# A change to a kernel

A Trainium2 kernel in raw Bass. Each change is traced through the code before it is run; then its result is given, and at the end why.

## The inputs

From the reference program:

~~~python
kernel_name = 'mk_decoder_preln_d1_seqx_r4_1e4f9d'
~~~

The reference program's inputs, by name, type and shape:

~~~text
x: float32 [2, 512, 1024]
ctx_4096: float32 [2, 1024, 1024]
L0_attn_q_codes: int32 [1024, 4096]
L0_attn_q_scales: float32 [8, 4096]
L0_attn_k_codes: int32 [1024, 1024]
L0_attn_k_scales: float32 [8, 1024]
L0_attn_v_codes: int32 [1024, 1024]
L0_attn_v_scales: float32 [8, 1024]
L0_attn_o_codes: int32 [4096, 1024]
L0_attn_o_scales: float32 [32, 1024]
L0_xattn_x1_scale: float32 [1]
L0_xattn_x1_zp: float32 [1]
L0_xattn_x2_scale: float32 [1]
L0_xattn_x2_zp: float32 [1]
L0_ffn_weight: float32 [1024, 1024]
~~~

## The kernel

This version passes the check below. Parts that the changes do not touch are left out, as marked.

~~~python
from contextlib import ExitStack
import numpy as np
import concourse.bass as bass
from concourse import mybir
ALU = mybir.AluOpType
ACT = mybir.ActivationFunctionType
AX_X = mybir.AxisListType.X
F32 = mybir.dt.float32
F16 = mybir.dt.float16
BF16 = mybir.dt.bfloat16
I32 = mybir.dt.int32
P = 128
B, S, D = 2, 512, 1024
NH, NKV, HD, GS = 32, 8, 128, 128
# ... lines 15 to 17 left out
KB = D // P
# ... lines 19 to 39 left out
SLOTS = B * RF
# ... lines 41 to 45 left out
Q_AHEAD = 2
K_TILES = B * NKV
# ... lines 48 to 57 left out
V_CUT_AT = {x: (8 + 2 * x, 9 + 2 * x) for x in range(4)}
Q_CUT_AT = {x: x - 8 for x in range(8, 8 + FIRST_PIECES)}
ABS_FROM = 3
ABS_AT = {x: (2 * (x - ABS_FROM), 2 * (x - ABS_FROM) + 1) for x in range(ABS_FROM, ABS_FROM + KB)}
# ... lines 62 to 64 left out
O_LAG = 3
O_BACK = UNITS * O_LAG
# ... lines 67 to 118 left out
def build(nc, x_in, ctx_in, codes, scales, q_scales, q_scalars, ffn_w, rope_cos, rope_sin, ident_in, mask_in, out):
    with ExitStack() as ctx:
# ... lines 121 to 138 left out
        sin_t = sb("sin_t", [P, S], F32)
# ... lines 140 to 198 left out
        def k_sum_of(m, j):
            return prob[:, j * S:(j + 1) * S] if m % 2 == 0 else x_acc[:, 6, j * S:(j + 1) * S]
        def k_part(m, l):
            return k_sb[:, m % NKV, l, m // NKV * S:(m // NKV + 1) * S]
        late_swap, late_rot = (x_acc[:, 7, j * S:(j + 1) * S] for j in range(2))
# ... lines 204 to 256 left out
        k_joined = sem("k_joined")
        k_swapped = sem("k_swapped")
        k_cosed = sem("k_cosed")
        k_sined = sem("k_sined")
        k_summed = sem("k_summed")
# ... lines 262 to 364 left out
        def known(n):
            return isinstance(n, int)
# ... lines 367 to 378 left out
        def _(sp):
# ... lines 380 to 470 left out
            def body(g, with_ctx=False):
                for i in range(SLOTS):
                    p = g * SLOTS + i
                    next_pieces(g, i)
                    if known(p):
                        if p == 0:
                            sp.wait_ge(v_done, V_TILES)
                            sp.wait_ge(k_done, KB * K_TILES)
# ... lines 479 to 496 left out
        def _(pe):
# ... lines 498 to 551 left out
            def q_part(g, i, kbs):
                h, b = divmod(i, B)
                p = g * SLOTS + i
                if kbs[0] == 0:
                    pe.wait_ge(piece_done, g * SLOTS + (2 * h + 2))
                    if known(p) and p == 0:
                        pe.wait_ge(h_ready, 2 * TT)
                    elif known(p) and p == 1:
                        pe.wait_ge(o_table_ready, 1)
                    elif known(p) and p <= FIRST_PIECES:
                        pe.wait_ge(q_summed, (1, 1, 3)[p - 2])
                    else:
                        pe.wait_ge(q_summed, p)
                for kb in kbs:
                    mm = three_products(q_bank(p), lambda l: w_a[:, l, (h % RING * KB + kb) * P:(h % RING * KB + kb + 1) * P],
                                        lambda l: hT[:, l, kb, b * S:(b + 1) * S], kb == 0, kb == KB - 1)
                if kbs[-1] == KB - 1:
                    mm.then_inc(q_done, 1)
            pe.wait_ge(const_landed, 16 * 2)
            turn_h(0)
            turn_k_rows()
            for t in range(1, TB):
                turn_h(t)
            for kb in range(KB):
                k_group(0, kb)
            for t in range(3):
                for kb in range(KB):
                    v_group(t, kb)
                turn_h(TB + t)
            for kb in range(KB):
                k_group(1, kb)
            for kb in range(KB):
                v_group(3, kb)
            turn_h(TT - 1)
            for x, (kind, n) in enumerate(PAIRS):
                if x == TABLE_AT:
                    turn_scales()
                for kb in range(KB):
                    k_group(K_ALONE + x, kb)
                    if kind == "V":
                        v_group(n, kb)
                    else:
                        q_part(0, n, range(kb, kb + 1))
            def scores(p, i, g, u):
                b, r = i % B, score_bank(i, u)
                if u == 0:
                    if known(p) and p == 0:
# ... lines 599 to 605 stand in the diff
                    pe.wait_ge(exp_done, p * 3 + (u - 1))
                for qb, off in SCORE_UNITS[u]:
                    w = (qb + 1) * P
                    o = score_ps[:, r, off:off + w]
                    q = [q_sb[:, l, qb * P:(qb + 1) * P] for l in range(2)]
                    k = [k_sb[:, bass.ds(g, 1), l, b * S:b * S + w].rearrange("p a t -> p (a t)") for l in range(2)]
                    pe.matmul(o, q[0], k[0], start=True, stop=False)
                    pe.matmul(o, q[0], k[1], start=False, stop=False)
                    mm = pe.matmul(o, q[1], k[0], start=False, stop=True)
                mm.then_inc(s_done[u], 1)
            def weigh(p, i, g):
                b = i % B
                pe.wait_ge(prob_turned, p * TURNED + TURNED)
                if known(p) and p == 0:
                    pe.wait_ge(v_ready, V_TILES)
                else:
                    pe.wait_ge(ao_ready, p)
                order = [(0, 0, 0), (0, 0, 1)] + [(kb, l, m) for kb in range(1, TB) for l, m in ((0, 0), (0, 1), (1, 0))]
                for kb, l, m in order + [(0, 1, 0)]:
                    at = kb + kb * TURN_STEP
                    mm = pe.matmul(pv_ps[:, kb * P:S],
                                   v_sb[:, bass.ds(g, 1), l, b * TB + kb, :].rearrange("p a d -> p (a d)"),
                                   probT[:, m, at:kb + (TB - 1) * TURN_STEP + 1:TURN_STEP, :],
                                   start=(kb, l, m) == (0, 0, 0), stop=(kb, l, m) == (0, 1, 0))
                mm.then_inc(pv_done, 1)
            def o_unit(p, i, k):
                h, cb = unit_of(i, k)
                o = o_banks[k % 2]
                if k == 0:
                    pe.wait_ge(o_codes_done, p - 2)
                    if cb == 0:
                        pe.wait_ge(ao_ready, p - 1)
                if known(p) and p == O_LAG and k < 2:
                    pe.wait_ge(*((v_ready, V_TILES), (q_summed, FIRST_PIECES))[k])
                else:
                    pe.wait_ge(o_added, p * UNITS + (k - O_BACK - 1))
                for b in range(B):
                    for l in range(2):
                        mm = pe.matmul(o[:, b, :], o_codes[:, h % RING, cb * P:(cb + 1) * P],
                                       ao[:, h % 2, l, b * S:(b + 1) * S], start=l == 0, stop=l == 1)
                mm.then_inc(o_done, 1)
            def slot(g, i):
                p = g * SLOTS + i
                prev = (g, i - 1) if i else (g - 1, SLOTS - 1)
                ahead = (g, i + Q_AHEAD) if i < SLOTS - Q_AHEAD else (g + 1, i + Q_AHEAD - SLOTS)
                has_prev = not (known(p) and p == 0)
                has_ahead = not (known(p) and p >= N_SLOTS - Q_AHEAD)
                has_o = not (known(p) and p < O_LAG)
                if known(p) and p == N_SLOTS - 1:
                    scores(p, i, g, 0)
                    o_unit(p - 1, prev[1], 3)
                    scores(p, i, g, 1)
                    o_unit(p, i, 0)
                    o_unit(p, i, 1)
                    scores(p, i, g, 2)
                    column_sums(0, 0)
                    o_unit(p, i, 2)
                    o_unit(p, i, 3)
# ... lines 664 to 669 stand in the diff
                    o_unit(p - 1, prev[1], 3)
                scores(p, i, g, 1)
                if has_o:
                    o_unit(p, i, 0)
                if has_ahead:
                    q_part(*ahead, range(0, 1))
                scores(p, i, g, 2)
                if has_ahead:
                    q_part(*ahead, range(1, 3))
                if has_o:
                    o_unit(p, i, 1)
                if has_ahead:
                    q_part(*ahead, range(3, KB))
                if has_o:
                    o_unit(p, i, 2)
                if has_prev:
                    weigh(p - 1, prev[1], prev[0])
            def two_units(b, k):
                n = TWO_FROM + b * UNITS + k
                if b == 0 and k % 2 == 0:
                    pe.wait_ge(o_codes_done, N_SLOTS - 1 + k // 2)
                if k == 0:
                    pe.wait_ge(ao_ready, (NH - 1) * B + b + 1)
                if b and k < 2:
                    pe.wait_ge(y_copied, k + 2)
                else:
                    pe.wait_ge(o_added, n - 1)
                for x in range(2):
                    for l in range(2):
                        mm = pe.matmul(o_banks[n % 2][:, x, :],
                                       o_codes[:, (NH - 1) % RING, (2 * k + x) * P:(2 * k + x + 1) * P],
                                       ao[:, (NH - 1) % 2, l, b * S:(b + 1) * S], start=l == 0, stop=l == 1)
                mm.then_inc(o_done, 1)
            def column_sums(b, h):
                if (b, h) == (0, 0):
                    pe.wait_ge(scal_ready, 1)
                    pe.wait_ge(ctx_free, 2 * B * KB + 1)
                pe.wait_ge(*[(q_summed, N_SLOTS), (exp_done, 3 * N_SLOTS - 1), (exp_done, 3 * N_SLOTS), (cc_ready, 1)]
                           [b * NB + h])
                for k in range(KB):
                    mm = pe.matmul(col_ps(b, h), ones_b[:, :], i2_tile(b * KB + k)[:, h * S:(h + 1) * S],
                                   start=(k == 0), stop=(k == KB - 1))
                mm.then_inc(col_summed, 1)
# ... lines 713 to 784 left out
            weigh(N_SLOTS - 1, SLOTS - 1, NKV - 1)
# ... lines 786 to 797 left out
                if 0 < t < TT - 1:
                    cross(t + 1)
                dense(t)
        @block.scalar
        def _(act):
            act.dma_start(ident[:, :], ident_in).then_inc(const_landed, 16)
            act.dma_start(swapped[:, 0:P], mask_in).then_inc(const_landed, 16)
            n_root = [0]
            def next_roots(k, c0=0):
                n_root[0] += 1
                act.wait_ge(var_ready, n_root[0])
                act.activation(root[:, 1, c0:c0 + k], root[:, 0, c0:c0 + k], ACT.Sqrt).then_inc(root_ready, 1)
            def piece(n, r, region, up, free):
                w, col = region
                act.wait_ge(piece_scaled, n + 1)
                act.wait_ge(*free)
                act.activation(w[:, 0, col:col + PIECE], stage_s[:, r, :], ACT.Copy, scale=up)\
                    .then_inc(piece_hi, 1)
            def swap(src, done):
                act.activation(swapped[0:64, :], src[64:128, :], ACT.Copy)
                act.activation(swapped[64:128, :], src[0:64, :], ACT.Copy).then_inc(done, 1)
            def h_part(t):
                for u in range(2):
                    act.wait_ge(h_turned, 2 * t + u + 1)
                    act.activation(hT[:, 0, 4 * u:4 * u + 4, t * P:(t + 1) * P],
                                   h_bank(t)[:, u, :].rearrange("p (k t) -> p k t", k=4), ACT.Copy, scale=H_UP)\
                        .then_inc(h_hi, 1)
            def v_scales(m):
                act.wait_ge(v_landed[m % V_STAGES], 32 * (m // V_STAGES + 1))
                act.activation(v_scaled_in(m), v_scaled_in(m), ACT.Copy, scale=W_UP).then_inc(v_up, 1)
            def v_upper(m):
                act.wait_ge(v_scaled, m + 1)
                act.activation(v_piece(m, 0), v_scaled_in(m), ACT.Copy).then_inc(v_hi, 1)
            def k_evict(m, kb):
                act.wait_ge(k_done, m * KB + kb + 1)
                if m >= 2:
                    act.wait_ge(*((k_cosed, k_joined)[kb], m - 1))
                act.activation(k_sum_of(m, kb), k_bank(m * KB + kb), ACT.Copy, scale=k_scale_of(m, kb))\
                    .then_inc(k_first, 1)
            def k_swap(m):
                act.wait_ge(k_joined, m + 1)
                if m:
                    act.wait_ge(k_summed, m)
# ... lines 841 to 851 stand in the diff
            def k_upper(m):
                act.wait_ge(k_summed, m + 1)
                if m % NKV == NKV // 2:
                    act.wait_ge(v_scaled, 2 * V_STAGES)
                act.activation(k_part(m, 0), rot[:, :], ACT.Copy).then_inc(k_hi, 1)
            def v_evict(i):
                act.wait_ge(v_done, i + 1)
                act.activation(v_part(i, 0), proj_ps[:, i % 2, :].rearrange("p (h d) -> p h d", h=RF), ACT.Copy,
                               scale=1.0 / (H_UP * W_UP)).then_inc(v_hi_done, 1)
            def q_swap(p):
                act.wait_ge(q_done, p + 1)
                if known(p) and p < Q_AHEAD:
                    act.wait_ge(k_summed, K_TILES - 2 + p)
                if not (known(p) and p == 0):
                    act.wait_ge(q_summed, p)
                swap(q_bank(p), q_swapped)
            def q_hi(p):
                act.wait_ge(q_summed, p + 1)
                if not (known(p) and p == 0):
                    act.wait_ge(s_done[2], p)
                act.activation(q_sb[:, 0, :], rot[:, :], ACT.Copy).then_inc(q_hi_done, 1)
            def exps(p, i, u):
                act.wait_ge(max_ready, p * 3 + (u + 1))
                if u < len(TURN_PARTS) and not (known(p) and p == 0):
                    act.wait_ge(prob_lo[u], p)
                for qb, off in SCORE_UNITS[u]:
                    w, c = (qb + 1) * P, SCORE_COL[qb]
                    ins = act.activation(prob[:, SCORE_AT[qb]:SCORE_AT[qb] + w],
                                         score_ps[:, score_bank(i, u), off:off + w], ACT.Exp,
                                         bias=neg_max[:, c:c + 1], scale=-1.0, accum_out=row_sum[:, c:c + 1])
                ins.then_inc(exp_done, 1)
            def o_cut(p, i):
                h, b = divmod(i, B)
                act.wait_ge(o_landed[i % 2], p * 8 + (16 - 8 * (i % 2)))
                if known(p) and p == 0:
                    act.wait_ge(v_done, V_TILES)
                if not (known(p) and p < RING * B):
                    act.wait_ge(o_done, p * UNITS - O_BACK)
                act.activation(o_codes[:, h % RING, b * PIECE:(b + 1) * PIECE], stage_o[:, i % 2, :], ACT.Copy,
                               bias=-CODE_ZERO).then_inc(o_codes_done, 1)
            def q_cut(p, i):
                free = (q_done, p + (RING - i % B))
                piece(p + FIRST_PIECES, i % 2, q_region(i), Q_UP, free)
            def prob_split(p, part):
                act.wait_ge(norm_done, p * 2 + (part + 1))
                if part == 0 and not (known(p) and p == 0):
                    act.wait_ge(prob_turned, p * TURNED)
                for at, to, w in prob_runs(part):
                    ins = act.activation(prob16[:, 0, to:to + w], prob[:, at:at + w], ACT.Copy)
                ins.then_inc(prob_hi[part], 1)
            def ao_part(p, i):
                h, b = divmod(i, B)
                act.wait_ge(pv_done, p + 1)
                if not (known(p) and p < 2 * B):
                    act.wait_ge(o_done, p * UNITS + (-UNITS * b - CB))
                act.activation(ao[:, h % 2, 0, b * S:(b + 1) * S], pv_ps, ACT.Copy, scale=O_UP / P_UP)\
                    .then_inc(ao_hi, 1)
            def abs_load(a):
                t, h = divmod(a, 2)
                act.dma_start(abs_in[h], wf_rows[t][:, h * S:(h + 1) * S]).then_inc(abs_landed[h], 16)
            def abs_part(a):
                t, h = divmod(a, 2)
                act.wait_ge(abs_landed[h], 16 * t + 16)
                act.activation(abs_in[h], abs_in[h], ACT.Abs, scale=1.0 / D,
                               accum_out=wf_mean[:, h, t:t + 1]).then_inc(abs_done, 1)
                act.wait_ge(abs_done, a + 1)
                if a + 2 < 2 * KB:
                    abs_load(a + 2)
            def wf_sign(u):
                raw, diff = wf_place(u)
                act.wait_ge(wf_clipped, u + 1)
                if u >= 2:
                    act.wait_ge(wf_split, u)
                act.activation(diff, raw, ACT.Sign).then_inc(wf_signed, 1)
            def wf_upper(u):
                act.wait_ge(wf_added, u + 1)
                if u >= 1:
                    act.wait_ge(wf_turned, 2 * 16 * u)
                act.activation(wf_halves[:, 0, :], wf_place(u)[1], ACT.Copy, scale=F_UP).then_inc(wf_hi, 1)
            def slot(g, i, with_ctx=False):
                p = g * SLOTS + i
                has_prev = not (known(p) and p == 0)
                has_next = not (known(p) and p >= N_SLOTS - 1)
                has_ahead = not (known(p) and p >= N_SLOTS - Q_AHEAD)
                has_piece = not (known(p) and p + FIRST_PIECES >= N_CUT)
                if with_ctx:
                    q, dst = ctx_half(g, i)
# ... lines 939 to 948 stand in the diff
                exps(p, i, 1)
                if known(p) and wf_late(p) is not None:
                    wf_upper(wf_late(p))
                if with_ctx:
                    act.wait_ge(ctx_landed, q * 16 + 16)
                    act.activation(ctx_raw[:, :], ctx_raw[:, :], ACT.Identity, scale=scal[:, 5:6],
                                   bias=scal[:, 3:4]).then_inc(ctx_scaled, 1)
# ... lines 956 to 961 stand in the diff
                if with_ctx:
                    act.wait_ge(ctx_clipped, q + 1)
                    act.activation(ctx_raw[:, :], ctx_raw[:, :], ACT.Copy, bias=ROUND).then_inc(ctx_rounded, 1)
                if has_ahead:
                    q_swap(p + Q_AHEAD)
                if known(p) and p == N_SLOTS - 1:
                    prob_split(p, 1)
                    o_cut(p, i)
                    column_part(0, 0)
                    ao_part(p - 1, i - 1)
                    return
                if has_prev:
                    ao_part(p - 1, (i - 1) % SLOTS)
                prob_split(p, 1)
                o_cut(p, i)
                if with_ctx:
                    act.wait_ge(ctx_rounded, q + 1)
                    act.activation(dst, ctx_raw[:, :], ACT.Copy, bias=-(ROUND + Q_MID)).then_inc(ctx_free, 1)
            def q_first(n):
                heads = (n // B + 1) * 2
                piece(n, n % 2, q_region(n), Q_UP, (k_done, KB * (NKV + heads)))
            next_roots(2, 0)
            act.dma_start(cos_t[:, :], rope_cos).then_inc(rope_landed, 16)
            act.dma_start(sin_t[:, :], rope_sin).then_inc(rope_landed, 16)
            act.dma_start(scal[:, 0:4], q_scalars.broadcast_to([P, 4])).then_inc(scal_landed, 16)
            next_roots(2, 2)
            h_part(0)
            v_scales(0)
            h_part(1)
            v_scales(1)
            v_upper(0)
            h_part(2)
            v_scales(2)
            v_upper(1)
            h_part(3)
            v_scales(3)
            v_upper(2)
            k_evict(0, 0)
            k_evict(0, 1)
            v_scales(4)
            v_upper(3)
            v_scales(5)
# ... lines 1004 to 1024 left out
            for x, (kind, n) in enumerate(PAIRS):
                m = K_ALONE + x
                cut, ahead = V_CUT_AT.get(x, ()), ABS_AT.get(x, ())
# ... lines 1028 to 1045 left out
                for a in ahead[:1]:
# ... lines 1047 to 1049 left out
                for a in ahead[1:]:
# ... lines 1051 to 1068 left out
            def y_copy(t):
                act.wait_ge(y_turned, t + 1)
                act.activation(x1_rows(t), o_banks[t % 2][:, :, :].rearrange("p h (k t) -> p (h k) t", t=P), ACT.Copy)\
                    .then_inc(y_copied, 1)
            def x1_round(t):
                act.wait_ge(x1_clipped, t - 1)
                act.activation(xn[t % 2], xn[t % 2], ACT.Copy, bias=ROUND).then_inc(x1_rounded, 1)
# ... lines 1076 to 1079 left out
            def x1_sum(t):
# ... lines 1081 to 1088 left out
                act.activation(i1[:, t % 2, :], xn[t % 2], ACT.Copy, bias=0.0 if t < 2 else -(ROUND + Q_MID),
                               accum_out=sums[:, 4 + t % 2:5 + t % 2]).then_inc(i1_ready, 1)
            def o_scale(k):
                n = TWO_FROM + UNITS + k
                act.wait_ge(o_done, n + 1)
                for x in range(2):
                    cb = 2 * k + x
                    ins = act.activation(late_unit(k)[:, x, :], o_banks[n % 2][:, x, :], ACT.Copy,
                                         scale=o_now[:, (NH - 1) % 2, cb:cb + 1])
                ins.then_inc(o_scaled, 1)
            def i1_T_part(t):
# ... lines 1100 to 1102 left out
                act.activation(i1_T[:, t % 2, :, :].rearrange("p k t -> p (k t)"),
                               q_ps.bitcast(BF16), ACT.Copy).then_inc(i1T_ready, 1)
            def h3_part(t):
                for u in range(2):
                    act.wait_ge(h3_turned, 2 * t + u + 1)
                    act.activation(h3_T[:, t % 2, 0, 4 * u:4 * u + 4, :],
                                   out_ps[:, u, :].rearrange("p (k t) -> p k t", k=4), ACT.Copy, scale=H_UP)\
# ... lines 1110 to 1152 left out
        def _(pool):
            def sine(swap_done, n, done):
                pool.wait_ge(swap_done, n + 1)
                pool.tensor_tensor(swapped[:, :], swapped[:, :], sin_t[:, :], ALU.mult).then_inc(done, 1)
            def norm(qb):
                at, w, col = SCORE_AT[qb], (qb + 1) * P, SCORE_COL[qb]
                return pool.tensor_scalar(prob[:, at:at + w], prob[:, at:at + w], row_inv[:, col:col + 1], P_UP,
                                          ALU.mult, ALU.mult)
            def prob_rest(p, part):
                pool.wait_ge(prob_hi[part], p + 1)
                for at, to, w in prob_runs(part):
                    ins = pool.tensor_tensor(prob16[:, 1, to:to + w], prob[:, at:at + w], prob16[:, 0, to:to + w],
                                             ALU.subtract)
                ins.then_inc(prob_lo[part], 1)
            def q_lo(p):
                pool.wait_ge(q_hi_done, p + 1)
                pool.tensor_tensor(q_sb[:, 1, :], rot[:, :], q_sb[:, 0, :], ALU.subtract).then_inc(q_ready, 1)
            def k_convert(m):
                pool.wait_ge(k_landed[m % 2], 16 * (m // 2 + 1))
                pool.tensor_scalar(k_codes(m // 2, m % 2 * 4, PIECE), stage_c[:, m % 2, :], -CODE_ZERO, 1.0,
                                   ALU.add, ALU.mult).then_inc(k_cut, 1)
            def v_lower(m):
                pool.wait_ge(v_hi, m + 1)
                pool.tensor_tensor(v_piece(m, 1), v_scaled_in(m), v_piece(m, 0), ALU.subtract).then_inc(v_cut, 1)
            def k_join(m):
                pool.wait_ge(k_rest, (m + 1) * K_BY_DVE)
                pool.tensor_tensor(k_sum_of(m, 0), k_sum_of(m, 0), k_sum_of(m, 1), ALU.add).then_inc(k_joined, 1)
            def k_lower(m):
                pool.wait_ge(k_hi, m + 1)
                pool.tensor_tensor(k_part(m, 1), rot[:, :], k_part(m, 0), ALU.subtract).then_inc(k_ready, 1)
# ... lines 1183 to 1197 left out
            sine(k_swapped, 0, k_sined)
# ... lines 1199 to 1202 left out
            sine(k_swapped, 1, k_sined)
            for x in range(len(PAIRS)):
# ... lines 1205 to 1212 left out
                if x:
                    sine(k_swapped, m - 1, k_sined)
# ... lines 1215 to 1223 left out
            def wf_add(u):
                raw, diff = wf_place(u)
                pool.wait_ge(wf_diff, u + 1)
                pool.tensor_tensor(diff, diff, raw, ALU.add).then_inc(wf_added, 1)
# ... lines 1228 to 1260 left out
            def x1_add(t):
# ... lines 1262 to 1265 left out
                pool.tensor_tensor(x1_rows(t), x1_rows(t), by_block(xs[:, t, :]), ALU.add).then_inc(x1_ready, 1)
# ... lines 1267 to 1269 left out
            def late_add(k):
                pool.wait_ge(o_scaled, k - LATE_UNITS[0] + 1)
                y = x_acc[:, 2 * k:2 * k + 2, S:B * S]
                pool.tensor_tensor(y, y, late_unit(k), ALU.add).then_inc(o_joined, 1)
# ... lines 1274 to 1284 left out
        def _(dve):
# ... lines 1286 to 1295 left out
            def row_roots(k, last, c0=0, between=lambda: None):
# ... lines 1297 to 1301 left out
                dve.tensor_scalar(root[:, 0, cs], mean_var[:, cs, 1], EPS, None, ALU.add).then_inc(var_ready, 1)
# ... lines 1303 to 1306 left out
                then_own(dve.tensor_tensor(root[:, 3, cs], root[:, 2, cs], root[:, 0, cs], ALU.mult))
                then_own(dve.tensor_tensor(root[:, 3, cs], root[:, 3, cs], root[:, 2, cs], ALU.mult))
                then_own(dve.tensor_scalar(root[:, 3, cs], root[:, 3, cs], -0.5, 1.5, ALU.mult, ALU.add))
                then_own(dve.tensor_tensor(root[:, 3, cs], root[:, 3, cs], root[:, 2, cs], ALU.mult))
            def normalise(dst, src, c):
                return dve.tensor_scalar(dst, src, mean_var[:, c, 0:1], root[:, 3, c:c + 1], ALU.subtract, ALU.mult)
            def piece_scale(n, r):
                dve.wait_ge(stage_landed[r], (n - r) * 16 + 32)
                dve.scalar_tensor_tensor(stage_s[:, r, :], stage_c[:, r, :], -CODE_ZERO, stage_s[:, r, :],
                                         ALU.add, ALU.mult).then_inc(piece_scaled, 1)
            def piece_lo(n, r, region, up):
                w, col = region
                dve.wait_ge(piece_hi, n + 1)
                dve.scalar_tensor_tensor(w[:, 1, col:col + PIECE], stage_s[:, r, :], up, w[:, 0, col:col + PIECE],
                                         ALU.mult, ALU.subtract).then_inc(piece_done, 1)
            def v_scale(m):
                dve.wait_ge(v_up, m + 1)
                dve.scalar_tensor_tensor(v_scaled_in(m), v_codes_in(m), -CODE_ZERO, v_scaled_in(m),
                                         ALU.add, ALU.mult).then_inc(v_scaled, 1)
            def k_add(m, *kbs):
                for kb in kbs:
                    dve.wait_ge(k_done, m * KB + kb + 1)
                    if kb < 2 * K_BY_ACT:
                        dve.wait_ge(k_first, m * K_BY_ACT + kb - K_BY_ACT + 1)
                    else:
                        dve.wait_ge(k_rest, m * K_BY_DVE + kb - 2 * K_BY_ACT + 1)
                    y = k_sum_of(m, kb % 2)
                    dve.scalar_tensor_tensor(y, k_bank(m * KB + kb), k_scale_of(m, kb), y, ALU.mult, ALU.add)\
                        .then_inc(k_rest, 1)
            def k_cos(m):
                dve.wait_ge(k_joined, m + 1)
                if m == 0:
                    dve.wait_ge(rope_landed, 16 * 2)
                else:
                    dve.wait_ge(k_ready, m)
                if m == K_TILES - 2:
                    dve.wait_ge(q_ready, 1)
                dve.tensor_tensor(rot[:, :], k_sum_of(m, 0), cos_t[:, :], ALU.mult).then_inc(k_cosed, 1)
            def k_sum(m):
                dve.wait_ge(k_sined, m + 1)
                dve.wait_ge(k_cosed, m + 1)
                dve.tensor_tensor(rot[:, :], rot[:, :], swapped[:, :], ALU.add).then_inc(k_summed, 1)
            def late_join():
                m = K_TILES - 1
                dve.wait_ge(k_rest, K_TILES * K_BY_DVE)
# ... lines 1352 to 1363 stand in the diff
                dve.tensor_tensor(k_part(m, 1), late_rot, k_part(m, 0), ALU.subtract).then_inc(k_ready, 1)
            def v_rest(i):
                dve.wait_ge(v_hi_done, i + 1)
                dve.scalar_tensor_tensor(v_part(i, 1), proj_ps[:, i % 2, :].rearrange("p (h d) -> p h d", h=RF),
                                         1.0 / (H_UP * W_UP), v_part(i, 0), ALU.mult, ALU.subtract).then_inc(v_ready, 1)
            def h_stats(t):
                dve.wait_ge(x_landed[t], 16)
                last_stats[0] = row_stats(t % TB, t, lambda t, h: x_acc[:, t, h * S:(h + 1) * S])
            last_stats = [None]
            def h_norm(t):
                if t >= TB:
                    dve.wait_ge(h_turned, 2 * (t - TB) + 2)
                normalise(hn[:, t % TB, :], x_acc[:, t, :], t % TB).then_inc(norm_ready, 1)
            def h_split(t, us=range(2)):
                for u in us:
                    dve.wait_ge(h_hi, 2 * t + u + 1)
                    dve.scalar_tensor_tensor(hT[:, 1, 4 * u:4 * u + 4, t * P:(t + 1) * P],
                                             h_bank(t)[:, u, :].rearrange("p (k t) -> p k t", k=4), H_UP,
                                             hT[:, 0, 4 * u:4 * u + 4, t * P:(t + 1) * P],
                                             ALU.mult, ALU.subtract).then_inc(h_ready, 1)
            def k_scales():
                dve.wait_ge(k_rows_turned, 1)
                turned = out_ps[:, 0, 0:KB // 2 * KV_STREAM].rearrange("p (c r) -> p c r", r=KV_STREAM)
                dve.tensor_scalar(k_scale[:, :, :], turned[:, :, 0:2 * NKV], K_UP, None, ALU.mult)\
                    .then_inc(k_scale_ready, 1)
            h_stats(0)
            h_stats(1)
            row_roots(2, last_stats[0], 0, lambda: h_stats(2))
            h_stats(3)
            h_norm(0)
            h_norm(1)
            row_roots(2, last_stats[0], 2, k_scales)
            h_norm(2)
            h_norm(3)
            v_scale(0)
            h_split(0)
            h_split(1)
            v_scale(1)
            h_split(2)
            v_scale(2)
            h_split(3)
            v_scale(3)
# ... lines 1406 to 1440 left out
            dve.tensor_scalar(scal[:, 6:7], scal[:, 1:2], -1.0, Q_MID, ALU.mult, ALU.add)
            dve.tensor_scalar(scal[:, 7:8], scal[:, 3:4], -1.0, Q_MID, ALU.mult, ALU.add)
            dve.tensor_scalar(scal[:, 8:9], scal[:, 3:4], -float(CTX), Q_MID * CTX, ALU.mult, ALU.add)
            dve.tensor_tensor(scal[:, 9:10], scal[:, 0:1], scal[:, 2:3], ALU.mult)
            then_own(dve.tensor_scalar(scal[:, 10:11], scal[:, 3:4], -float(CTX), Q_MID * CTX, ALU.mult, ALU.add))
            dve.tensor_tensor(scal[:, 10:11], scal[:, 10:11], scal[:, 6:7], ALU.mult).then_inc(ctx_free, 1)
            dve.memset(ones_b[:, :], 1.0).then_inc(scal_ready, 1)
            def q_cos(p):
                dve.wait_ge(q_swapped, p + 1)
                dve.tensor_tensor(q_bank(p), q_bank(p), cos_t[:, :], ALU.mult).then_inc(q_cosed, 1)
            def q_sum(p):
                dve.wait_ge(q_sined, p + 1)
                dve.wait_ge(q_cosed, p + 1)
                if known(p) and p < Q_AHEAD:
                    dve.wait_ge(k_ready, K_TILES - 2 + p)
                if not (known(p) and p == 0):
                    dve.wait_ge(q_ready, p)
                dve.tensor_tensor(rot[:, :], q_bank(p), swapped[:, :], ALU.add).then_inc(q_summed, 1)
            def scale_table():
                dve.wait_ge(scale_rows_turned, 1)
                turned = pv_ps.rearrange("p (c r) -> p r c", c=UNITS)
                for s0, row, step, n in O_ROWS:
                    ins = dve.tensor_scalar(o_table[:, s0:s0 + n, :], turned[:, row:row + (n - 1) * step + 1:step, :],
                                            1.0 / O_UP, None, ALU.mult)
                ins.then_inc(o_table_ready, 1)
                dve.wait_ge(o_table_ready, 1)
            def wf_difference(u):
# ... lines 1468 to 1471 left out
                dve.scalar_tensor_tensor(diff, diff, wf_mean[:, 0, u % KB:u % KB + 1], raw, ALU.mult, ALU.subtract)\
                    .then_inc(wf_diff, 1)
            def wf_lower(u):
                dve.wait_ge(wf_hi, u + 1)
                dve.scalar_tensor_tensor(wf_halves[:, 1, :], wf_place(u)[1], F_UP, wf_halves[:, 0, :],
                                         ALU.mult, ALU.subtract).then_inc(wf_split, 1)
# ... lines 1478 to 1513 left out
            dve.tensor_tensor(wf_mean[:, 0, :], wf_mean[:, 0, :], wf_mean[:, 1, :], ALU.add).then_inc(mean_ready, 1)
            def maxima(p, i, u):
                dve.wait_ge(const_ready, 2)
                dve.wait_ge(s_done[u], p + 1)
                for qb, off in SCORE_UNITS[u]:
                    w, c = (qb + 1) * P, SCORE_COL[qb]
                    s = score_ps[:, score_bank(i, u), off:off + w]
                    ins = dve.tensor_tensor_reduce(s, s, mask_b[:, S - w:S], -1.0, MAX_FROM, ALU.add, ALU.min,
# ... lines 1522 to 1532 left out
            def o_add(p, i, k):
# ... lines 1534 to 1538 left out
                if known(p) and p < O_LAG + B:
                    ins = dve.tensor_scalar(y, u, s, None, ALU.mult)
                else:
                    ins = dve.scalar_tensor_tensor(y, u, s, y, ALU.mult, ALU.add)
                ins.then_inc(o_added, 1)
            def add_two(b, k):
                dve.wait_ge(o_done, TWO_FROM + b * UNITS + k + 1)
                u = o_banks[k % 2]
                for x in range(2):
                    y, cb = x_acc[:, 2 * k + x, b * S:(b + 1) * S], 2 * k + x
                    ins = dve.scalar_tensor_tensor(y, u[:, x, :], o_now[:, (NH - 1) % 2, cb:cb + 1], y, ALU.mult, ALU.add)
                ins.then_inc(o_added, 1)
            def ao_rest(p, i):
                h, b = divmod(i, B)
                dve.wait_ge(ao_hi, p + 1)
                dve.scalar_tensor_tensor(ao[:, h % 2, 1, b * S:(b + 1) * S], pv_ps, O_UP / P_UP,
                                         ao[:, h % 2, 0, b * S:(b + 1) * S], ALU.mult, ALU.subtract)\
                    .then_inc(ao_ready, 1)
            def slot(g, i):
                p = g * SLOTS + i
                has_prev = not (known(p) and p == 0)
                has_next = not (known(p) and p >= N_SLOTS - 1)
                has_ahead = not (known(p) and p >= N_SLOTS - Q_AHEAD)
                has_o = not (known(p) and p < O_LAG)
                has_piece = not (known(p) and p + FIRST_PIECES >= N_CUT)
                n = p + FIRST_PIECES
                if known(p) and p == N_SLOTS - 1:
                    j = o_scales(g, i)
                    maxima(p, i, 0)
                    o_add(p - 1, i - 1, 3)
                    maxima(p, i, 1)
                    dve.wait_ge(o_now_ready, j)
                    o_add(p, i, 0)
                    maxima(p, i, 2)
                    dve.wait_ge(exp_done, p * 3 + 2)
                    dve.reciprocal(row_inv[:, 0:3], row_sum[:, 0:3]).then_inc(inv_ready[0], 1)
                    dve.wait_ge(exp_done, p * 3 + 3)
                    dve.reciprocal(row_inv[:, 3:4], row_sum[:, 3:4]).then_inc(inv_ready[1], 1)
                    wf_lower(wf_late(p))
                    j = o_scales(g, i, NH)
                    o_add(p, i, 1)
                    wf_difference(wf_early(p))
                    o_add(p, i, 2)
                    o_add(p, i, 3)
                    ao_rest(p - 1, i - 1)
                    for k in range(UNITS):
                        o_add(N_SLOTS, 0, k)
                    dve.wait_ge(o_now_ready, j)
                    return
                if has_o and i % B:
                    j = o_scales(g, i)
                if i or known(p):
                    maxima(p, i, 0)
                if known(p) and p == 0:
                    wf_difference(0)
                if has_next:
                    q_sum(p + 1)
                if not (i or known(p)):
                    maxima(p, i, 0)
                if has_o and not (known(p) and p == O_LAG):
                    o_add(p - 1, (i - 1) % SLOTS, 3)
                maxima(p, i, 1)
                if has_o:
                    if i % B:
# ... lines 1603 to 1610 stand in the diff
                    piece_scale(n, i % 2)
                dve.wait_ge(exp_done, p * 3 + 3)
                dve.reciprocal(row_inv[:, 3:4], row_sum[:, 3:4]).then_inc(inv_ready[1], 1)
                if known(p) and wf_late(p) is not None:
                    wf_lower(wf_late(p))
                if has_piece:
                    piece_lo(n, i % 2, q_region(i), Q_UP)
                if has_o:
                    o_add(p, i, 1)
                if known(p) and wf_early(p) is not None:
# ... lines 1621 to 1626 stand in the diff
                    ao_rest(p - 1, (i - 1) % SLOTS)
            def body(g, with_ctx=False):
                for i in range(SLOTS):
                    slot(g, i)
            def x1_part():
                dve.wait_ge(y_turned, 1)
                dve.wait_ge(xs_landed[0], 16)
                y = o_banks[0][:, :, :].rearrange("p h (k t) -> p (h k) t", t=P)
                dve.tensor_tensor(x1_rows(0), y, by_block(xs[:, 0, :]), ALU.add).then_inc(x1_first, 1)
            def x1_stats(c, t):
                dve.wait_ge(*((x1_ready, t) if t else (x1_first, 1)))
                return row_stats(c, t)
            def x1_norm(t, c):
                normalise(by_block(xn[t % 2]), x1_rows(t), c).then_inc(x1_normed, 1)
            def x1_quant(t):
                dve.wait_ge(x1_scaled, t + 1)
                then_own(dve.tensor_scalar(xn[t % 2], xn[t % 2], 0.0, ROUND, ALU.max, ALU.add))
                dve.tensor_scalar(xn[t % 2], xn[t % 2], ROUND + QMAX, ROUND + Q_MID,
                                  ALU.min, ALU.subtract).then_inc(x1_shifted, 1)
            def x2_part(t, between=lambda: None):
                b = t // TB
                dve.wait_ge(i1_ready, t + 1)
                then_own(dve.tensor_tensor(sums[:, 6:7], sums[:, 4 + t % 2:5 + t % 2], scal[:, 7:8], ALU.mult))
                for h in range(NB):
                    dve.wait_ge(xat_done, 2 * t + h + 1)
                    y = (rot, swapped)[h][:, :]
                    if h:
                        between()
                    dve.scalar_tensor_tensor(y, score_ps[:, h, :], sums[:, 6:7], cc[:, b, h * S:(h + 1) * S],
                                             ALU.add, ALU.add).then_inc(x2_ready, 1)
                dve.wait_ge(x2_ready, 2 * t + 2)
                for h in range(NB):
                    x1 = x1_rows(t, h)
                    ins = dve.scalar_tensor_tensor(x1, by_block((rot, swapped)[h][:, :]), scal[:, 9:10], x1,
                                                   ALU.mult, ALU.add)
                then_own(ins)
            def h3_norm(t):
                normalise(by_block(h3[t % 2]), x1_rows(t), 0).then_inc(h3_ready, 1)
            def h3_lo(t):
                for u in range(2):
                    dve.wait_ge(h3_hi, 2 * t + u + 1)
                    dve.scalar_tensor_tensor(h3_T[:, t % 2, 1, 4 * u:4 * u + 4, :],
                                             out_ps[:, u, :].rearrange("p (k t) -> p k t", k=4), H_UP,
                                             h3_T[:, t % 2, 0, 4 * u:4 * u + 4, :],
                                             ALU.mult, ALU.subtract).then_inc(h3_split, 1)
            def y_part(t, h):
                dve.wait_ge(ffn_done, 2 * t + h + 1)
                x2 = x1_rows(t, h)
                dve.scalar_tensor_tensor(x2, by_block(proj_ps[:, h, :]), 1.0 / (H_UP * F_UP), x2, ALU.mult, ALU.add)\
# ... lines 1676 to 1778 left out
~~~

## The check

Each version is built for the chip and then run in the instruction-level simulator with its race detector on. The run must end, and the outputs must be finite and agree with the reference within bounds. A version can fail by a data race, a semaphore race, a deadlock, NaN or inf, wrong values, a read of memory that it has not written, or a refusal by the build. The simulator fills memory that was never written with NaN and refuses most reads of bytes that still belong to an earlier tile.

## Change 1, to the kernel above

~~~diff
--- before.py
+++ after.py
@@ -599,7 +599,7 @@
                         pe.wait_ge(k_ready, K_TILES - 1)
                         pe.wait_ge(k_first, K_TILES * K_BY_ACT)
                         pe.wait_ge(k_rest, K_TILES * K_BY_DVE)
-                    if known(p) and p == O_LAG:
+                    if known(p) and p == O_LAG + 1:
                         pe.wait_ge(k_ready, K_TILES)
                     pe.wait_ge(q_ready, p + 1)
                 if not (known(p) and 3 * p + u < 2):
@@ -664,6 +664,17 @@
                     weigh(p - 1, prev[1], prev[0])
                     o_unit(N_SLOTS, 0, 0)
                     o_unit(N_SLOTS, 0, 1)
+                    return
+                if known(p) and p < O_LAG:
+                    scores(p, i, g, 0)
+                    scores(p, i, g, 1)
+                    q_part(*ahead, range(0, 4))
+                    if p == 0:
+                        scores(p, i, g, 2)
+                    q_part(*ahead, range(4, KB))
+                    if p:
+                        scores(p, i, g, 2)
+                        weigh(p - 1, prev[1], prev[0])
                     return
                 scores(p, i, g, 0)
                 if has_o and not (known(p) and p == O_LAG):
@@ -841,11 +852,6 @@
                 if m == K_TILES - 2:
                     act.wait_ge(q_summed, 1)
                 swap(k_sum_of(m, 0), k_swapped)
-            def late_swaps():
-                act.wait_ge(k_joined, K_TILES)
-                y = k_sum_of(K_TILES - 1, 0)
-                act.activation(late_swap[0:64, :], y[64:128, :], ACT.Copy)
-                act.activation(late_swap[64:128, :], y[0:64, :], ACT.Copy).then_inc(k_swapped, 1)
             def late_upper():
                 act.wait_ge(k_summed, K_TILES)
                 act.activation(k_part(K_TILES - 1, 0), late_rot, ACT.Copy).then_inc(k_hi, 1)
@@ -939,10 +945,6 @@
                     tile = ctx_rows[bass.ds((g - 1) * 4 + i // 2, 1), :, (i % 2) * S:(i % 2 + 1) * S]
                     act.wait_ge(ctx_free, q + 1)
                     act.dma_start(ctx_raw[:, :], tile.rearrange("a p n -> (a p) n")).then_inc(ctx_landed, 16)
-                if known(p) and p == 1:
-                    late_swaps()
-                if known(p) and p == 2:
-                    late_upper()
                 exps(p, i, 0)
                 if has_next:
                     q_hi(p + 1)
@@ -956,6 +958,8 @@
                 exps(p, i, 2)
                 if has_piece:
                     q_cut(p, i)
+                if known(p) and p == O_LAG:
+                    late_upper()
                 if known(p) and wf_early(p) is not None:
                     wf_sign(wf_early(p))
                 prob_split(p, 0)
@@ -1352,12 +1356,14 @@
                 dve.tensor_tensor(k_sum_of(m, 0), k_sum_of(m, 0), k_sum_of(m, 1), ALU.add).then_inc(k_joined, 1)
                 dve.wait_ge(k_joined, K_TILES)
                 dve.tensor_tensor(late_rot, k_sum_of(m, 0), cos_t[:, :], ALU.mult).then_inc(k_cosed, 1)
+            def late_sine():
+                y = k_sum_of(K_TILES - 1, 0)
+                dve.tensor_tensor(late_swap[0:64, :], y[64:128, :], sin_t[64:128, :], ALU.mult)
+                dve.tensor_tensor(late_swap[64:128, :], y[0:64, :], sin_t[0:64, :], ALU.mult).then_inc(k_sined, 1)
             def late_sum():
-                dve.wait_ge(k_swapped, K_TILES)
-                dve.tensor_tensor(late_swap, late_swap, sin_t[:, :], ALU.mult).then_inc(k_sined, 1)
                 dve.wait_ge(k_sined, K_TILES)
                 dve.wait_ge(k_cosed, K_TILES)
-                dve.tensor_tensor(late_rot, late_rot, late_swap, ALU.add).then_inc(k_summed, 1)
+                dve.tensor_tensor(late_rot, late_rot, late_swap, ALU.subtract).then_inc(k_summed, 1)
             def late_lower():
                 m = K_TILES - 1
                 dve.wait_ge(k_hi, K_TILES)
@@ -1603,8 +1609,6 @@
                         dve.wait_ge(o_now_ready, j)
                     o_add(p, i, 0)
                 maxima(p, i, 2)
-                if known(p) and p < 3:
-                    (late_join, late_sum, late_lower)[p]()
                 dve.wait_ge(exp_done, p * 3 + 2)
                 dve.reciprocal(row_inv[:, 0:3], row_sum[:, 0:3]).then_inc(inv_ready[0], 1)
                 if has_piece:
@@ -1621,6 +1625,8 @@
                     wf_difference(wf_early(p))
                 if has_o:
                     o_add(p, i, 2)
+                if known(p) and p <= O_LAG:
+                    (late_join, late_sine, late_sum, late_lower)[p]()
                 if has_ahead:
                     q_cos(p + Q_AHEAD)
                 if has_prev:
~~~

### Trace

1. The diff, hunk by hunk.
 - PE `scores`: the `k_ready >= K_TILES` wait moves from p = 3 to p = 4.
 - PE `slot`: p = 0, 1, 2 get their own order of `scores`, `q_part` and `weigh` (score banks, `q_bank`, `pv_ps`).
 - ACT: `late_swaps` is deleted, and with it one `k_swapped` increment and a `k_joined` wait.
 - ACT `slot`: `late_upper` moves from p = 2, before `exps(p, i, 0)`, to p = 3, after `q_cut`.
 - DVE: the new `late_sine` writes `late_swap` from `k_sum_of(15, 0)` and `sin_t`. `late_sum` loses its swap wait and multiply, and subtracts.
 - DVE `slot`: the late steps leave the place after `maxima(p, i, 2)` and go after `o_add(p, i, 2)`, for p = 0 to 3.

2. Sizes. SLOTS = 8 = B*RF, K_TILES = 16, KB = 8. The late tile is m = 15, an odd one, so `k_sum_of(15, 0)` is `x_acc[:, 6, 0:512]` and `k_sum_of(15, 1)` is `x_acc[:, 6, 512:1024]`. `late_swap` is `x_acc[:, 7, 0:512]` and `late_rot` is `x_acc[:, 7, 512:1024]`. `k_part(15, l)` is `k_sb[:, 7, l, 512:1024]`.

3. Is the k_ready wait at p = 4 too late for a reader? `scores` reads `k_sb[:, bass.ds(g, 1), l, b * S:...]`. Tile 15 is group 7, batch 1, so its first reader is p = 57. At p = 3 the read is of group 0, batch 1, which is tile 8, covered by `pe.wait_ge(k_ready, K_TILES - 1)` at p = 0. The moved wait still precedes p = 57.

4. Does the new arithmetic keep the value? Before: swap[0:64] = y[64:128]*sin[0:64], swap[64:128] = y[0:64]*sin[64:128], then ADD. For a plain ADD to give a half rotation, sin_t must carry the sign: rows 0 to 63 hold -s and rows 64 to 127 hold +s. After: swap[0:64] = y[64:128]*(+s) and swap[64:128] = y[0:64]*(-s), the exact negation of the old product, and `ALU.subtract` negates again. This needs the two halves of the table to be equal in magnitude, as a half rotation has it. The lines that build `rope_sin` are left out, so this rests on the form of the rotation.

5. Are the operands legal? First instruction: inputs `y[64:128, :]` and `sin_t[64:128, :]`, both starting at partition 64, with output at 0. Second: both inputs at 0, output at 64. The Trainium skill's VectorE page warns of two SBUF inputs that start in different quadrants; here they agree in each instruction. Only the output moves, and each instruction covers 64 partitions. All are F32 SBUF at aligned columns, if x_acc is F32 like the tables.

6. Who wrote the inputs of `late_sine`? `sin_t` comes by DMA; DVE waited `rope_landed, 16 * 2` in `k_cos(0)`. y comes from `late_join` at p = 0, followed there by `dve.wait_ge(k_joined, K_TILES)`. Hence DVE at p = 1 has already seen the sum complete.

7. Does anything still touch `late_swap` when DVE overwrites it at p = 1? Previously ACT wrote it. DVE reaches the new place after `exp_done, 1*3 + 3`, and ScalarE is strict FIFO, so earlier ACT work is over. Old contents of row 7 were x, read by DVE itself. Other uses may stand in unseen lines, which are not guessed at.

8. Is the RAW chain on DVE closed? `late_join` increments `k_cosed` to 16 for late_rot. `late_sine` increments `k_sined` to 16 on its second instruction only; the first finishes earlier, since the VectorE queue is strict FIFO and a held or later instruction does not pass it. `late_sum` waits both at 16 and then writes `late_rot`, giving `k_summed` = 16. ACT `late_upper` waits that, reads late_rot, and increments `k_hi` to 16. DVE `late_lower` waits `k_hi`, reads late_rot and k_part(15, 0), and increments `k_ready` to 16.

9. Semaphore mixing. `k_sined` gets 15 increments from Pool; `k_sum(14)` waits for 15 before the DVE one. `k_joined` likewise: `k_cos(14)` waits 15. `k_ready`: `q_sum(1)` at p = 0 waits K_TILES - 1 = 15, so the DVE increment at p = 3 comes after Pool's. `k_swapped` ends at 15; the printed remaining waits are Pool's `sine(k_swapped, m - 1, ...)`, while `late_sum`, which wanted 16, lost its wait.

10. Does `o_add` overwrite the late buffers now that they live longer? At p = 3, `o_unit` starts head 0 (`ao_ready, p - 1` = 2), with four units per slot, so k = 0, 1, 2 are cb = 0, 1, 2. Cb 3 follows in slot 4, then 4, 5, 6; cb 7 comes in slot 5. `unit_of` is left out, but the counts agree: slots 3 to 64 are 62 slots, 31 heads, leaving NH - 1 to `two_units`. Thus x_acc[6] is first written in slot 4 and x_acc[7] in slot 5, on DVE after `late_lower`, whose `k_hi` wait also orders ACT's read.

11. PE order at p = 0: scores 0, 1, `q_part` of slot 2 for kb 0..3, scores 2, kb 4..7. The `q_part` start waits `piece_done` 4 and `q_summed` 1, neither of which needs scores(0, 2). Kb 0 came before scores 2 already, so the first overwrite of `q_bank(2)` has the same guard. The open group in between sits in another bank than the scores, as it did with kb 0 open.

12. p = 1: slot 3 waits `piece_done` 4 and `q_summed` 1. p = 2: slot 4 waits `piece_done` 6 and `q_summed` 3. Could these depend on scores(2, 2), now issued later? Piece 5 is made by DVE at p = 1, `q_sum(2)` too, after `q_swap(2)` of ACT at p = 0, which needs `q_done` 3 from PE at p = 0. No dependence on p = 2's third unit. `weigh(p - 1)` keeps its place after scores 2, and `ao_ready` p - 1 comes from DVE's preceding slot. Nothing of the old body is lost: `has_o` is false and `has_ahead` true for p < 3.

13. Could the late chain close a cycle at p = 3? ACT: `exps(3, 3, 2)` needs `maxima(3, 3, 2)`, ahead of `late_lower` on DVE; `q_cut(3)` needs `piece_scaled`, also ahead. `late_upper` needs `k_summed` 16 from p = 2. DVE before `late_lower`: `o_add(3, 3, 2)` needs PE `o_unit` 2 of slot 3, whose `o_added` wait is 12 + 2 - 1 - 12 = 1. `q_part` of slot 5 waits `q_summed` 5, from `q_sum(4)` early in DVE slot 3. PE slot 4 then waits `k_ready` 16, which needs nothing from slot 4. The tuple index reaches 3 with four entries. No cycle.

14. Weighing. Every changed wait has a producer ahead of it. The riskiest new access is the DVE write and read of `late_swap` with its sign flip; the access is closed by `dve.wait_ge(k_sined, K_TILES)` in `late_sum`, and the value by the signed table that the old ADD required. What remains is unseen use of x_acc[7] and the unseen table. The forecast is a pass.

Verdict before the run: it passes the check (chance of passing: 87 in 100).

### Result

The version passed the check. It also gave the right result on a Trainium2 chip.

## Why change 1 passed

A near version deadlocked:

~~~text
DeadlockException: Deadlock detected!
simulate(): machine quiescent with 8 timeline(s) still parked — deadlock:
  Core 0: DVE waits for PE, PE waits for DVE.
  The program has branches, so an instruction said to be still to come may never run.
  Core 0: DVE is stuck at I-10882 (CustomDveAnt, kernel.py:1527): s_done0 (Sem169) is 3 and must be >= 4. PE I-2542 (Matmult, kernel.py:614) would add 1, but comes 3 instructions after I-2539, where PE is stuck; 36 more instructions would add to it.
[cut]
~~~

From that version to this one:

~~~diff
--- before.py
+++ after.py
@@ -600,5 +600,5 @@
                         pe.wait_ge(k_first, K_TILES * K_BY_ACT)
                         pe.wait_ge(k_rest, K_TILES * K_BY_DVE)
-                    if known(p) and p == O_LAG:
+                    if known(p) and p == O_LAG + 1:
                         pe.wait_ge(k_ready, K_TILES)
                     pe.wait_ge(q_ready, p + 1)
~~~

The fragile point is where PE starts to require the last K tile. `late_lower` supplies the sixteenth `k_ready`, and it now runs late in DVE slot 3, behind `maxima(p, i, 0)` and `o_add(p, i, 2)`. Those need PE's scores and output units of slot 3.

The near version differs only in `if known(p) and p == O_LAG:`. Its PE waits for `k_ready` 16 before the unit 0 scores of slot 3, while DVE needs those scores before it can reach `late_lower`. The message fits: `s_done0 (Sem169) is 3 and must be >= 4`, with PE stuck 3 instructions before the `Matmult` that would add 1. The printed part does not name PE's semaphore; the wait on `k_ready` is the only line that differs from the version that passed.

With `p == O_LAG + 1` PE issues all of slot 3 first, including `o_unit(p, i, 2)`. DVE and ACT then reach `late_lower` and `late_upper`, and PE's slot 4 wait is met. It is still early enough: tile 15 is group 7, batch 1, first read at p = 57, and the wait `k_ready >= K_TILES - 1` at p = 0 covers the earlier tiles.

The deciding rule comes from the code: a wait must not precede, on its own queue, work that its producer needs. The message confirms the cycle.

The trace in hindsight. The forecast was right. Step 13 decided it: DVE needs only PE's slot 3 work before `late_lower`, and slot 4's `k_ready` 16 "needs nothing from slot 4". Step 3 rightly gives p = 57 as the first reader. Recounted, `o_added` 1, `q_summed` 5 and `piece_done` 6 hold. Step 13 omits `q_cut`'s second wait on `q_done`; RING is left out. Steps 4, 7, 10 and 11 rest partly on unseen lines: the table, other uses of the buffer, `unit_of` and the bank layout. The check and the chip run settle the sign flip and the buffer lifetimes for this version. Step 14 ranked `late_swap` as riskiest, though the near run points to the place of the moved wait.

To carry over. When a producer moves later on its queue, list what it now stands behind, and check that the consumer's wait comes after the consumer's own instructions that feed that list, yet before the first real read.
